# A change to a kernel

A Trainium2 kernel in Tile for eight cores. Each change is traced through the code before it is run; then its result is given, and at the end why.

## The reference

~~~python
import numpy as np
import jax
import jax.numpy as jnp
def _softmax(x, axis=-1):
    return jax.nn.softmax(x, axis=axis)
def _gelu(x):
    return jax.nn.gelu(x, approximate=True)
def _silu(x):
    return jax.nn.silu(x)
def _sigmoid(x):
    return jax.nn.sigmoid(x)
def _layernorm(x, axis=-1, eps=1e-05):
    m = jnp.mean(x, axis=axis, keepdims=True)
    v = jnp.var(x, axis=axis, keepdims=True)
    return (x - m) / jnp.sqrt(v + eps)
def _scatter_add(tgt, idx, src, axis=0):
    return tgt.at[idx].add(src)
def _segment_sum(src, seg, n):
    return jax.ops.segment_sum(src, seg, n)
kernel_name = 'mk_seq_postln_d1_jaxref_r8_2de4f1'
def setup_float32(seed: int=0):
    np.random.seed(seed)
    _w = jnp.asarray
    def _L0_attn_setup():
        import jax, jax.numpy as jnp
        import numpy as np
        B, S, D = (8, 512, 128)
        H, DK, DV, L = (8, 64, 64, 32)
        key = jax.random.key(0)
        ks = jax.random.split(key, 6)
        x = jax.random.normal(ks[0], (B, S, D), dtype=jnp.float32)
        sd = 1.0 / np.sqrt(D)
        Wq = jax.random.normal(ks[1], (D, H * DK), dtype=jnp.float32) * sd
        Wk = jax.random.normal(ks[2], (D, H * DK), dtype=jnp.float32) * sd
        Wv = jax.random.normal(ks[3], (D, H * DV), dtype=jnp.float32) * sd
        betas = jax.random.normal(ks[4], (1, H, 1, DV), dtype=jnp.float32)
        Wo = jax.random.normal(ks[5], (H * DV, D), dtype=jnp.float32) * (1.0 / np.sqrt(H * DV))
        return {'x': x, 'Wq': Wq, 'Wk': Wk, 'Wv': Wv, 'betas': betas, 'Wo': Wo}
    _L0_attn_in = _L0_attn_setup()
    def _L0_ffn_setup():
        import jax, jax.numpy as jnp
        import numpy as np
        B, S, H, F, E = (4, 256, 128, 512, 8)
        key = jax.random.key(0)
        ks = jax.random.split(key, 8)
        s = 1.0 / np.sqrt(H)
        sf = 1.0 / np.sqrt(F)
        return {'x': jax.random.normal(ks[0], (B, S, H), jnp.float32), 'wr': jax.random.uniform(ks[1], (H, E), jnp.float32, -s, s), 'br': jax.random.uniform(ks[2], (E,), jnp.float32, -s, s), 'w1': jax.random.uniform(ks[3], (E, H, F), jnp.float32, -s, s), 'b1': jax.random.uniform(ks[4], (E, F), jnp.float32, -s, s), 'w2': jax.random.uniform(ks[5], (E, F, H), jnp.float32, -sf, sf), 'b2': jax.random.uniform(ks[6], (E, H), jnp.float32, -sf, sf)}
    _L0_ffn_in = _L0_ffn_setup()
    _d = {'L0_attn_x': _L0_attn_in['x'], 'L0_attn_Wq': _L0_attn_in['Wq'], 'L0_attn_Wk': _L0_attn_in['Wk'], 'L0_attn_Wv': _L0_attn_in['Wv'], 'L0_attn_betas': _L0_attn_in['betas'], 'L0_attn_Wo': _L0_attn_in['Wo'], 'L0_ffn_wr': _L0_ffn_in['wr'], 'L0_ffn_br': _L0_ffn_in['br'], 'L0_ffn_w1': _L0_ffn_in['w1'], 'L0_ffn_b1': _L0_ffn_in['b1'], 'L0_ffn_w2': _L0_ffn_in['w2'], 'L0_ffn_b2': _L0_ffn_in['b2']}
    _x0 = _d['L0_attn_x']
    _d['L0_attn_x'] = jax.random.normal(jax.random.fold_in(jax.random.key(0), 1), (1, 2048, 128), dtype=_x0.dtype)
    del _x0
    return _d
def reference_float32(L0_attn_x, L0_attn_Wq, L0_attn_Wk, L0_attn_Wv, L0_attn_betas, L0_attn_Wo, L0_ffn_wr, L0_ffn_br, L0_ffn_w1, L0_ffn_b1, L0_ffn_w2, L0_ffn_b2):
    def _L0_attn_ref(x, Wq, Wk, Wv, betas, Wo):
        import jax, jax.numpy as jnp
        import numpy as np
        B, S, D = (8, 512, 128)
        H, DK, DV, L = (8, 64, 64, 32)
        b, s, d = x.shape
        n_seq = s // L
        xs = x.reshape(b, n_seq, L, d)
        def proj(W, dh):
            p = xs @ W
            return p.reshape(b, n_seq, L, H, dh).transpose(1, 0, 3, 2, 4)
        q = proj(Wq, DK)
        k = proj(Wk, DK)
        v = proj(Wv, DV)
        scale = 1.0 / np.sqrt(DK)
        gate = jax.nn.sigmoid(betas)
        mem0 = jnp.zeros((b, H, DK, DV), dtype=x.dtype)
        z0 = jnp.ones((b, H, DK, 1), dtype=x.dtype) / DK
        def step(carry, inp):
            mem, z = carry
            q_s, k_s, v_s = inp
            sq = jax.nn.elu(q_s) + 1.0
            att_mem = sq @ mem / (sq @ z)
            sk = jax.nn.elu(k_s) + 1.0
            mem = mem + jnp.einsum('bhlk,bhlv->bhkv', sk, v_s)
            z = z + sk.sum(axis=-2, keepdims=True).transpose(0, 1, 3, 2)
            att_dot = jax.nn.softmax(jnp.einsum('bhik,bhjk->bhij', q_s, k_s) * scale, axis=-1)
            att = att_dot @ v_s
            att = gate * att_mem + (1.0 - gate) * att
            return ((mem, z), att)
        _, outs = jax.lax.scan(step, (mem0, z0), (q, k, v))
        out = outs.transpose(1, 0, 3, 2, 4).reshape(b, s, H * DV)
        return out @ Wo
    def _L0_ffn_ref(x, wr, br, w1, b1, w2, b2):
        import jax, jax.numpy as jnp
        import numpy as np
        B, S, H, F, E = (4, 256, 128, 512, 8)
        scores = jnp.einsum('bsh,he->bse', x, wr) + br
        expert_id = jnp.argmax(scores, axis=-1)
        h = jnp.einsum('bsh,ehf->ebsf', x, w1) + b1[:, None, None, :]
        h = jax.nn.gelu(h, approximate=False)
        y = jnp.einsum('ebsf,efh->ebsh', h, w2) + b2[:, None, None, :]
        one_hot = jax.nn.one_hot(expert_id, E, dtype=x.dtype)
        out = jnp.einsum('ebsh,bse->bsh', y, one_hot)
        return out
    x = L0_attn_x
    x = _layernorm(x + _L0_attn_ref(x, L0_attn_Wq, L0_attn_Wk, L0_attn_Wv, L0_attn_betas, L0_attn_Wo), axis=-1)
    x = _layernorm(x + _L0_ffn_ref(x, L0_ffn_wr, L0_ffn_br, L0_ffn_w1, L0_ffn_b1, L0_ffn_w2, L0_ffn_b2), axis=-1)
    return x
_drawn_inputs = setup_float32
def setup_float32(seed=0):
    import zlib
    import numpy as np
    out = dict(_drawn_inputs(seed))
    spreads = {}
    factors = {'L0_ffn_b1': 3.144}
    for name, (base, spread) in spreads.items():
        noise = np.random.default_rng([zlib.crc32(name.encode()), seed]).standard_normal(out[name].shape)
        drawn = base * np.exp(spread * noise) if base else spread * noise
        out[name] = jnp.asarray(drawn.astype(out[name].dtype))
    for name, factor in factors.items():
        out[name] = (out[name] * factor).astype(out[name].dtype)
    return out
def setup_inputs():
    return {k: jnp.asarray(v).astype(jnp.bfloat16) for k, v in setup_float32(0).items()}
def reference(**inputs):
    out = reference_float32(**{k: v.astype(jnp.float32) for k, v in inputs.items()})
    return jax.tree.map(lambda v: v.astype(jnp.bfloat16), out)
~~~

## The kernel

This version passes the check below.

~~~python
import numpy as np
import ml_dtypes
import concourse.bass as bass
from concourse import mybir
BF = mybir.dt.bfloat16
F32 = mybir.dt.float32
U32 = mybir.dt.uint32
AF = mybir.ActivationFunctionType
ALU = mybir.AluOpType
AX = mybir.AxisListType
def input_shard_spec():
    return {"L0_attn_x": (None, ("core_a", "core_b", "hbm"), None)}
def _consts():
    p = np.arange(128)
    ident = np.eye(128, dtype=np.float32)
    cen = np.concatenate([ident - 1.0 / 128.0, np.zeros((128, 8), np.float32), np.full((128, 4), 1.0 / 128.0, np.float32)], axis=1)
    ktab = np.where(p[:, None, None] == p[None, None, :], np.arange(8, dtype=np.float32)[None, :, None], 99.0)
    ktab = np.broadcast_to(ktab, (128, 8, 128)).reshape(128, 1024)
    iota = np.broadcast_to(np.arange(128, dtype=np.float32)[None, :], (128, 128))
    z0 = np.zeros((128, 4, 65), np.float32)
    z0[:, :, 64] = 1.0 / 64.0
    win = np.zeros((128, 15, 128), np.float32)
    win[:, 8:] = ident[:, None, :]
    bf = ml_dtypes.bfloat16
    misc = np.concatenate([cen, z0.reshape(128, 260), iota], axis=1)
    return ident.astype(bf), misc.astype(bf), ktab.astype(bf), win.reshape(128, 1920).astype(bf)
def kernel(tc, ins, outs):
    nc = tc.nc
    x, out = ins["L0_attn_x"], outs[0]
    c_id, c_misc, c_k, c_win = _consts()
    d_id = nc.inline_tensor(c_id, name="cst_id")
    d_misc = nc.inline_tensor(c_misc, name="cst_misc")
    d_k = nc.inline_tensor(c_k, name="cst_k")
    d_win = nc.inline_tensor(c_win, name="cst_win")
    PE = nc.tensor
    V = nc.vector
    S = nc.scalar
    G = nc.gpsimd
    SY = nc.sync
    with tc.sbuf_pool(name="sb", bufs=1) as sb, tc.psum_pool(name="ps", bufs=1) as ps, tc.manual_schedule():
        PS = ps.tile([128, 4096], F32, offset=0, name="PS")
        def R(b, c0, n):
            return PS[:, b * 512 + c0:b * 512 + c0 + n]
        def RB(b, c0, n):
            return R(b, c0, n // 2).bitcast(BF)
        def R2(b, c0, n):
            return PS[:, b * 512:b * 512 + 1024].rearrange("p (r f) -> p r f", r=2)[:, :, c0:c0 + n]
        def T(shape, name, dt=BF):
            return sb.tile(shape, dt, name=name)
        def T2(shape, name, dt=BF):
            return [sb.tile(shape, dt, name=f"{name}{t}") for t in range(2)]
        xt = T([128, 2, 128], "xt")
        wq = T([128, 512], "wq")
        wk = T([128, 512], "wk")
        wv = T([128, 512], "wv")
        wo = T([128, 4, 128], "wo")
        bet = T([128, 4], "bet")
        wr = T([128, 8], "wr")
        brb = T([128, 8], "brb")
        w1 = T([128, 8, 512], "w1")
        w2 = T([128, 8, 512], "w2")
        b1p = T([128, 512], "b1p")
        b2p = T([128, 128], "b2p")
        idt = T([128, 128], "idt")
        misc = T([128, 528], "misc")
        ktab = T([128, 1024], "ktab")
        dg = T([128, 8, 128], "dg")
        ident = idt[:]
        cen = misc[:, 0:128]
        cmat = misc[:, 0:136]
        z0 = misc[:, 140:400]
        iota = misc[:, 400:528]
        SY.dma_start(out=xt[:], in_=x[0].rearrange("(t p) f -> p t f", p=128))
        S.dma_start(out=idt[:], in_=d_id[:, :])
        SY.dma_start(out=wk[:], in_=ins["L0_attn_Wk"][:, :])
        S.dma_start(out=wv[:], in_=ins["L0_attn_Wv"][:, :])
        SY.dma_start(out=wq[:], in_=ins["L0_attn_Wq"][:, :])
        SY.dma_start(out=bet[:], in_=ins["L0_attn_betas"][0, :, 0, :].rearrange("(c r) d -> (r d) c", r=2))
        SY.dma_start(out=wo[:], in_=ins["L0_attn_Wo"][:, :].rearrange("(c p) f -> p c f", p=128))
        SY.dma_start(out=wr[:], in_=ins["L0_ffn_wr"][:, :])
        SY.dma_start(out=misc[:], in_=d_misc[:, :])
        S.preload_act_table_set("natural_log_exp_and_others")
        inv = T([128, 128], "inv")
        zer = T([128, 260], "zer")
        vg = T2([128, 8, 65], "vg")
        V.memset(inv[:], 1.0 / 128.0)
        ones = T([128, 128], "ones")
        V.memset(ones[:], 1.0)
        V.memset(zer[:], 0.0)
        for t in range(2):
            V.memset(vg[t][:, :, 64:65], 1.0)
        pid = G.partition_id()
        G.dma_start(out=dg[:].rearrange("p a b -> p (a b)"), in_=d_win[:, bass.ds(pid * 128, 1024)])
        G.memset(b1p[:], 0.0)
        G.memset(b2p[:], 0.0)
        SY.dma_start(out=ktab[:], in_=d_k[:, :])
        SY.dma_start(out=brb[:], in_=ins["L0_ffn_br"][:].partition_broadcast(128))
        SY.dma_start(out=b1p[0:8, :], in_=ins["L0_ffn_b1"][:, :])
        SY.dma_start(out=b2p[0:8, :], in_=ins["L0_ffn_b2"][:, :])
        w1d = ins["L0_ffn_w1"][:, :, :].rearrange("e d f -> d e f")
        w2d = ins["L0_ffn_w2"][:, :, :].rearrange("e (p c) h -> p e (c h)", c=4)
        ones4 = ones[:].unsqueeze(1).to_broadcast([128, 4, 128])
        def fill(b, n):
            for _ in range(n):
                PE.matmul(R(b, 0, 512).rearrange("p (a f) -> p a f", a=4), inv[:], ones4, start=True, stop=True)
        def addone(b):
            PE.matmul(R(b, 0, 512).rearrange("p (a f) -> p a f", a=4), inv[:], ones4, start=True, stop=False, skip_group_check=True)
        TK = [slice(0, 128), slice(128, 256)]
        def f4(ap):
            return ap.rearrange("p (a f) -> p a f", a=4)
        fill(7, 3)
        addone(2)
        addone(3)
        for t in range(2):
            PE.transpose(RB(0, 64 * t, 128), xt[:, t, :], ident)
        xT = T([128, 256], "xT")
        V.tensor_copy(xT[:], RB(0, 0, 256))
        sk = T2([128, 512], "sk")
        ek = T2([128, 512], "ek")
        for t in range(2):
            PE.matmul(R(2 + t, 0, 512), xT[:, TK[t]], wk[:], start=False, stop=True, skip_group_check=True)
        for t in range(2):
            PE.matmul(R(4 + t, 0, 512), xT[:, TK[t]], wv[:], start=True, stop=True)
        def v3(t):
            return R(4 + t, 0, 512).rearrange("p (h d) -> p h d", h=8)
        for t in range(2):
            S.activation(ek[t][:], R(2 + t, 0, 512), AF.Exp, bias=-1.0)
            V.scalar_tensor_tensor(sk[t][:], ek[t][:], 1.0, R(2 + t, 0, 512), ALU.min, ALU.max)
        for t in range(2):
            S.activation(vg[t][:, :, 0:64], v3(t), AF.Copy)
        kT = T2([128, 4, 128], "kT")
        qT = T2([128, 4, 128], "qT")
        eq = T2([128, 4, 128], "eq")
        sqT = T2([128, 4, 128], "sqT")
        def proj_k(t):
            for pr in range(4):
                PE.matmul(R(1, pr * 128, 128), wk[:, pr * 128:pr * 128 + 128], xT[:, TK[t]], start=True, stop=True)
        def proj_q(t):
            addone(0)
            for pr in range(4):
                PE.matmul(R(0, pr * 128, 128), wq[:, pr * 128:pr * 128 + 128], xT[:, TK[t]], start=False, stop=(pr == 3), skip_group_check=True)
        def copy_k(t):
            S.activation(kT[t][:], f4(R(1, 0, 512)), AF.Copy)
        def copy_q(t):
            S.activation(qT[t][:], f4(R(0, 0, 512)), AF.Copy, bias=-1.0)
        def exp_q(t):
            S.activation(eq[t][:], f4(R(0, 0, 512)), AF.Exp, bias=-1.0)
        def sq(t):
            V.scalar_tensor_tensor(sqT[t][:], eq[t][:], 1.0, f4(R(0, 0, 512)), ALU.min, ALU.max)
        proj_k(0)
        proj_q(0)
        copy_k(0)
        copy_q(0)
        exp_q(0)
        gate = T([128, 4], "gate", F32)
        gat1 = T([128, 4], "gat1", F32)
        clo = T([128, 8], "clo")
        woT = T([128, 4, 128], "woT")
        wof = T([128, 4, 128], "wof", F32)
        wsm = T([128, 4, 9], "wsm", F32)
        ohf = T2([128, 8], "ohf", F32)
        woa = T2([128, 4, 136], "woa")
        wol = T2([128, 4, 8], "wol")
        def gates():
            S.activation(gate[:], bet[:], AF.Exp, scale=-1.0)
        def gates2():
            V.tensor_scalar(gate[:], gate[:], 1.0, None, ALU.add)
            V.reciprocal(gate[:], gate[:])
            V.tensor_scalar(gat1[:], gate[:], -1.0, 1.0, ALU.mult, ALU.add)
        def wo_tr():
            for c in range(4):
                PE.transpose(RB(7, 64 * c, 128), wo[:, c, :], ident)
            PE.matmul(R(6, 260, 8), cen, wr[:], start=True, stop=True)
        def wr_copy():
            V.tensor_copy(misc[:, 128:136], R(6, 260, 8))
            V.tensor_tensor(clo[:], R(6, 260, 8), misc[:, 128:136], ALU.subtract)
        def wo_copy():
            S.activation(woT[:], RB(7, 0, 512).rearrange("p (a f) -> p a f", a=4), AF.Copy)
        def wo_mul():
            for c in range(4):
                o = R(6, 272 + c * 16, 9)
                PE.matmul(o, woT[:, c, :], misc[:, 128:137], start=True, stop=False, skip_group_check=True)
                PE.matmul(o[:, 0:8], woT[:, c, :], clo[:], start=False, stop=True, skip_group_check=True)
        def wo_f():
            S.activation(wsm[:], R(6, 272, 64).rearrange("p (a f) -> p a f", a=4)[:, :, 0:9], AF.Copy)
        def wo_gate():
            G.tensor_tensor(wof[:], wo[:], wsm[:, :, 8:9].to_broadcast([128, 4, 128]), ALU.subtract)
            for k, gt in ((1, gat1), (0, gate)):
                gr = T([128, 4, 8], f"gr{k}", F32)
                G.tensor_tensor(woa[k][:, :, 0:128], wof[:], gt[:].unsqueeze(2).to_broadcast([128, 4, 128]), ALU.mult)
                G.tensor_tensor(gr[:], wsm[:, :, 0:8], gt[:].unsqueeze(2).to_broadcast([128, 4, 8]), ALU.mult)
                G.tensor_copy(woa[k][:, :, 128:136], gr[:])
                G.tensor_tensor(wol[k][:], gr[:], woa[k][:, :, 128:136], ALU.subtract)
        def hs(h):
            return slice(64 * (h % 2), 64 * (h % 2) + 64)
        def tot():
            for h in range(8):
                f = 65 * (h // 2)
                for t in range(2):
                    PE.matmul(R(6, f, 65)[hs(h), :], sk[t][:, h * 64:h * 64 + 64], vg[t][:, h, :], start=(t == 0), stop=(t == 1))
        def tot0():
            for h in range(8):
                PE.matmul(R(7, 65 * (h // 2), 65)[hs(h), :], sk[0][:, h * 64:h * 64 + 64], vg[0][:, h, :], start=True, stop=True)
        tb = T([128, 260], "tb")
        t0b = T([128, 4, 65], "t0b")
        every = T([128, 8, 260], "every")
        fin = T2([128, 128], "fin")
        allo = T2([128, 8, 128], "allo")
        def scores(t):
            for pr in range(4):
                for s in range(4):
                    for par in range(2):
                        r = slice(64 * par, 64 * par + 64)
                        q0 = slice(32 * s, 32 * s + 32)
                        PE.matmul(R(4 + par, 128 * t + 32 * pr, 32)[q0, :], qT[t][r, pr, q0], kT[t][r, pr, q0], start=True, stop=True)
        stb = T2([128, 4, 3, 65], "stb")
        sbk = (2, 0)
        def states(t):
            for s in (3, 2, 1):
                for h in range(8):
                    pr = h // 2
                    PE.matmul(R(sbk[t] + pr // 2, 195 * (pr % 2) + 65 * (s - 1), 65)[hs(h), :], sk[t][0:32 * s, h * 64:h * 64 + 64], vg[t][0:32 * s, h, :], start=True, stop=True)
        def copy_states(t, half, e):
            o = stb[t][:, 2 * half:2 * half + 2].rearrange("p a s f -> p (a s f)")
            i = R(sbk[t] + half, 0, 390)
            if e == "A":
                S.activation(o, i, AF.Copy)
            else:
                V.tensor_copy(o, i)
        mx = T2([128, 2, 4], "mx", F32)
        sd = T2([128, 2, 4, 32], "sd", F32)
        P = T2([128, 2, 4, 32], "P")
        Pn = T2([128, 2, 4, 32], "Pn")
        PT = T2([128, 2, 4, 32], "PT")
        sm = T2([128, 2, 4], "sm", F32)
        def sm_max(t):
            v = R2(4, 128 * t, 128).rearrange("p r (a k) -> p r a k", a=4)
            V.tensor_reduce(mx[t][:], v, AX.X, ALU.max)
            V.tensor_tensor(sd[t][:], v, mx[t][:].unsqueeze(3).to_broadcast([128, 2, 4, 32]), ALU.subtract)
        def sm_exp(t):
            S.activation(P[t][:], sd[t][:], AF.Exp, scale=0.125)
        def sm_sum(t):
            V.tensor_reduce(sm[t][:], P[t][:], AX.X, ALU.add)
            V.reciprocal(sm[t][:], sm[t][:])
        def sm_mul(t, e):
            e.tensor_tensor(Pn[t][:], P[t][:], sm[t][:].unsqueeze(3).to_broadcast([128, 2, 4, 32]), ALU.mult)
        def sm_tr(t):
            V.transpose(PT[t][:].rearrange("p r a k -> p (r a k)"), Pn[t][:].rearrange("p r a k -> p (r a k)"))
        asT = T2([128, 4, 4, 32], "asT")
        def seg_att(t):
            for h in range(8):
                for s in range(4):
                    r = slice(32 * s, 32 * s + 32)
                    PE.matmul(R(4 + s, 384 + 32 * (h // 2), 32)[hs(h), :], vg[t][r, h, 0:64], PT[t][r, h % 2, h // 2, :], start=True, stop=True)
        def copy_as(t):
            for half in range(2):
                i = PS[:, (4 + 2 * half) * 512:(6 + 2 * half) * 512].rearrange("p (s f) -> p s f", s=2)[:, :, 384:512].rearrange("p s (c q) -> p s c q", c=4)
                S.activation(asT[t][:, :, 2 * half:2 * half + 2].rearrange("p c s q -> p s c q"), i, AF.Copy)
        nbk = (2, 4)
        def nv(t, par, c0=0, n=260):
            return R(nbk[t] + par, c0, n)
        def mem_local(t):
            for par in range(2):
                r = slice(64 * par, 64 * par + 64)
                if t == 0:
                    PE.matmul(nv(t, par), sqT[t][r, 0, :], zer[r, :], start=True, stop=False, skip_group_check=True)
                else:
                    for pr in range(4):
                        PE.matmul(nv(t, par, 65 * pr, 65), sqT[t][r, pr, :], t0b[r, pr, :], start=(pr == 0), stop=False, skip_group_check=True)
            for pr in range(4):
                for s in (1, 2, 3):
                    for par in range(2):
                        r = slice(64 * par, 64 * par + 64)
                        q0 = slice(32 * s, 32 * s + 32)
                        PE.matmul(nv(t, par, 65 * pr, 65)[q0, :], sqT[t][r, pr, q0], stb[t][r, pr, s - 1, :], start=False, stop=False, skip_group_check=True)
        mp = T([128, 4, 65], "mp")
        def prior():
            PE.matmul(R(6, 0, 260), ident, z0, start=True, stop=False)
            for r8 in range(8):
                PE.matmul(R(6, 0, 260), dg[:, 7 - r8, :], every[:, r8, :], start=False, stop=(r8 == 7))
        def mem_prior(t):
            for pr in range(4):
                for par in range(2):
                    r = slice(64 * par, 64 * par + 64)
                    PE.matmul(nv(t, par, 65 * pr, 65), sqT[t][r, pr, :], mp[r, pr, :], start=False, stop=(pr == 3), skip_group_check=True)
        att = T2([128, 4, 2, 64], "att")
        rm = T2([128, 2, 4], "rm", F32)
        am = T2([128, 4, 128], "am")
        jk = T2([128, 128], "jk")
        var = T2([128, 1], "var", F32)
        rstd = T2([128, 1], "rstd", F32)
        lg = T2([128, 8], "lg", F32)
        x1 = T2([128, 128], "x1")
        m8 = T2([128, 8], "m8", F32)
        i8 = T2([128, 8], "i8", U32)
        fi = T2([128, 1], "fi", F32)
        D = T2([128, 1024], "D")
        oh = T2([128, 128], "oh")
        ohT = T2([128, 128], "ohT")
        xm = T2([128, 8, 128], "xm")
        def att_norm(t):
            v = R2(nbk[t], 0, 260).rearrange("p r (a k) -> p r a k", a=4)
            V.reciprocal(rm[t][:], v[:, :, :, 64])
            V.tensor_tensor(att[t][:].rearrange("p a r d -> p r a d"), v[:, :, :, 0:64], rm[t][:].unsqueeze(3).to_broadcast([128, 2, 4, 64]), ALU.mult)
        def rp(t):
            return R(7, 136 * t, 136)
        def proj_early(t):
            r = rp(t)
            PE.matmul(r, xT[:, TK[t]], cmat, start=True, stop=False, skip_group_check=True)
            PE.matmul(r[:, 128:136], xT[:, TK[t]], clo[:], start=False, stop=False, skip_group_check=True)
            for c in range(4):
                a = asT[t][:, c].rearrange("p s q -> p (s q)")
                PE.matmul(r, a, woa[1][:, c, :], start=False, stop=False, skip_group_check=True)
                PE.matmul(r[:, 128:136], a, wol[1][:, c, :], start=False, stop=False, skip_group_check=True)
        def att_tr(t):
            for c in range(4):
                PE.transpose(RB(6, 64 * c, 128), att[t][:, c].rearrange("p b d -> p (b d)"), ident)
        def copy_am(t):
            S.activation(am[t][:, 0:2], RB(6, 0, 256).rearrange("p (a f) -> p a f", a=2), AF.Copy)
            V.tensor_copy(am[t][:, 2:4], RB(6, 128, 256).rearrange("p (a f) -> p a f", a=2))
        def proj_late(t):
            for c in range(4):
                PE.matmul(rp(t), am[t][:, c, :], woa[0][:, c, :], start=False, stop=False, skip_group_check=True)
                PE.matmul(rp(t)[:, 128:136], am[t][:, c, :], wol[0][:, c, :], start=False, stop=(c == 3), skip_group_check=True)
        def norm1(t):
            S.activation(jk[t][:], rp(t)[:, 0:128], AF.Square, scale=float(128 ** -0.5), accum_out=var[t][:])
            S.activation(var[t][:], var[t][:], AF.Ln, bias=1e-5)
            S.activation(rstd[t][:], var[t][:], AF.Exp, scale=-0.5)
            S.activation(x1[t][:], rp(t)[:, 0:128], AF.Copy, scale=rstd[t][:])
        def rd_lg(t):
            V.scalar_tensor_tensor(lg[t][:], rp(t)[:, 128:136], rstd[t][:, 0:1], brb[:], ALU.mult, ALU.add)
        def rd_max(t):
            V.max(m8[t][:], lg[t][:])
        def rd_idx(t):
            V.max_index(i8[t][:], m8[t][:], lg[t][:])
        def rd_fi(t):
            V.tensor_copy(fi[t][:], i8[t][:, 0:1])
        def rd_D(t, i):
            V.tensor_scalar(D[t][:, 512 * i:512 * i + 512], ktab[:, 512 * i:512 * i + 512], fi[t][:, 0:1], None, ALU.is_equal)
        def rd_oh(t):
            V.tensor_scalar(oh[t][:], iota, fi[t][:, 0:1], None, ALU.is_equal)
            V.tensor_scalar(ohf[t][:], iota[:, 0:8], fi[t][:, 0:1], None, ALU.is_equal)
        xbk = (2, 0)
        def route_mm(t):
            for i in range(2):
                PE.matmul(R(xbk[t] + i, 0, 512), x1[t][:], D[t][:, 512 * i:512 * i + 512], start=True, stop=True)
            PE.matmul(R(7, 272, 128), oh[t][:], ident, start=True, stop=True)
        def copy_xm(t, i, e):
            o, p = xm[t][:, 4 * i:4 * i + 4, :], f4(R(xbk[t] + i, 0, 512))
            if e == "A":
                S.activation(o, p, AF.Copy)
            else:
                V.tensor_copy(o, p)
        def copy_oh(t):
            V.tensor_copy(ohT[t][:], R(7, 272, 128))
        w1v = w1[:].rearrange("p e (f c) -> p e c f", c=4)
        b1v = b1p[:].rearrange("p (f c) -> p c f", c=4)
        w2v = w2[:].rearrange("p e (c h) -> p e c h", c=4)
        g = T2([128, 4, 128], "g")
        hbk = (4, 6)
        def up(t, i):
            for k in range(2):
                fc = 2 * i + k
                o = R(hbk[t] + i, 128 * k, 128)
                for e in range(8):
                    PE.matmul(o, w1v[:, e, fc, :], xm[t][:, e, :], start=(e == 0), stop=False)
                PE.matmul(o, b1v[:, fc, :], ohT[t][:], start=False, stop=True)
        def gelu(t, i):
            S.activation(g[t][:, 2 * i:2 * i + 2, :], R(hbk[t] + i, 0, 256).rearrange("p (a f) -> p a f", a=2), AF.Gelu)
        ym = T2([128, 8, 128], "ym")
        ybk = (2, 0)
        def rs(t):
            return R(4 + t, 0, 128)
        def res(t):
            PE.matmul(rs(t), ident, x1[t][:], start=True, stop=False, skip_group_check=True)
            PE.matmul(rs(t), ohT[t][:], b2p[:], start=False, stop=False, skip_group_check=True)
        def down(t, e0, n):
            b, c = ybk[t] + e0 // 4, 128 * (e0 % 4)
            for fc in range(4):
                PE.matmul(R(b, c, 128 * n), g[t][:, fc, :], w2v[:, e0:e0 + n, fc, :], start=(fc == 0), stop=(fc == 3))
        def mask_v(t, e0, n):
            b, c = ybk[t] + e0 // 4, 128 * (e0 % 4)
            V.tensor_tensor(ym[t][:, e0:e0 + n, :], R(b, c, 128 * n).rearrange("p (a f) -> p a f", a=n), oh[t][:, e0:e0 + n].unsqueeze(2).to_broadcast([128, n, 128]), ALU.mult)
        def mask_s(t, e):
            S.activation(ym[t][:, e, :], R(ybk[t] + e // 4, 128 * (e % 4), 128), AF.Copy, scale=ohf[t][:, e:e + 1])
        def esum(t, e0, n):
            for k in range(e0, e0 + n):
                PE.matmul(rs(t), ident, ym[t][:, k, :], start=False, stop=(k == 7), skip_group_check=True)
        st6 = T2([128, 6], "st6", F32)
        mv = T2([128, 2], "mv", F32)
        lv = T2([128, 1], "lv", F32)
        r2 = T2([128, 1], "r2", F32)
        def norm2(t):
            V.bn_stats(st6[t][:], rs(t))
            V.bn_aggr(mv[t][:], st6[t][:])
            S.activation(lv[t][:], mv[t][:, 1:2], AF.Ln, bias=1e-5)
            S.activation(r2[t][:], lv[t][:], AF.Exp, scale=-0.5)
            V.tensor_scalar(fin[t][:], rs(t), mv[t][:, 0:1], r2[t][:, 0:1], ALU.subtract, ALU.mult)
        with tc.collective(replica_groups=[list(range(8))], shared_outs=[every[:], allo[0][:], allo[1][:]], sems=3) as cc:
            def gather(t):
                inc = cc.remote_dma_broadcast_einops(allo[t][:], fin[t][:], remote_sem=cc.sems[1 + t], repeat="R p f -> S p R f")
                cc.wait_inc(cc.sems[1 + t], inc, acquire=[allo[t][:]])
            def store(t):
                SY.dma_start(out=out[0].rearrange("(r u p) f -> p u r f", r=8, u=2, p=128)[:, t], in_=allo[t][:])
            wo_tr()
            gates()
            tot()
            tbi = V.tensor_copy(tb[:], R(6, 0, 260))
            inc = cc.remote_dma_broadcast_einops(every[:], tb[:], remote_sem=cc.sems[0], repeat="R p f -> S p R f")
            cc.wait_inc(cc.sems[0], inc, acquire=[every[:]])
            for di in (SY.dma_start(out=w1[:, 0:4], in_=w1d[:, 0:4]),
                       SY.dma_start(out=w1[:, 4:8], in_=w1d[:, 4:8]),
                       SY.dma_start(out=w2[:, 0:4], in_=w2d[:, 0:4]),
                       SY.dma_start(out=w2[:, 4:8], in_=w2d[:, 4:8])):
                tc.add_manual_dep(di.ins, tbi.ins.name, mybir.DependencyInfo(mybir.DependencyClass.Sync, mybir.DependencyReason.DATA), reason="after exchange")
            proj_k(1)
            scores(0)
            states(0)
            wo_copy()
            sm_max(0)
            wr_copy()
            copy_states(0, 0, "A")
            sm_exp(0)
            tot0()
            wo_mul()
            copy_states(0, 1, "A")
            sq(0)
            copy_k(1)
            sm_sum(0)
            gates2()
            proj_q(1)
            wo_f()
            wo_gate()
            sm_mul(0, V)
            copy_q(1)
            fill(1, 2)
            sm_tr(0)
            exp_q(1)
            mem_local(0)
            scores(1)
            sm_max(1)
            prior()
            S.activation(t0b[:], f4(R(7, 0, 260)), AF.Copy)
            seg_att(0)
            sm_exp(1)
            sq(1)
            V.tensor_copy(mp[:].rearrange("p a f -> p (a f)"), R(6, 0, 260))
            states(1)
            copy_as(0)
            mem_prior(0)
            sm_sum(1)
            copy_states(1, 0, "A")
            copy_states(1, 1, "A")
            att_norm(0)
            sm_mul(1, G)
            mem_local(1)
            proj_early(0)
            att_tr(0)
            copy_am(0)
            sm_tr(1)
            mem_prior(1)
            proj_late(0)
            seg_att(1)
            att_norm(1)
            norm1(0)
            fill(3, 2)
            rd_lg(0)
            rd_max(0)
            rd_idx(0)
            rd_fi(0)
            att_tr(1)
            copy_as(1)
            copy_am(1)
            rd_D(0, 0)
            rd_D(0, 1)
            rd_oh(0)
            proj_early(1)
            proj_late(1)
            route_mm(0)
            norm1(1)
            copy_xm(0, 0, "A")
            copy_xm(0, 1, "V")
            copy_oh(0)
            rd_lg(1)
            rd_max(1)
            rd_idx(1)
            rd_fi(1)
            rd_D(1, 0)
            rd_D(1, 1)
            rd_oh(1)
            S.preload_act_table_set("gelu_and_others")
            fill(0, 1)
            up(0, 0)
            gelu(0, 0)
            route_mm(1)
            copy_xm(1, 0, "A")
            copy_xm(1, 1, "V")
            copy_oh(1)
            up(0, 1)
            gelu(0, 1)
            up(1, 0)
            gelu(1, 0)
            up(1, 1)
            gelu(1, 1)
            S.preload_act_table_set("natural_log_exp_and_others")
            res(0)
            res(1)
            down(0, 0, 4)
            mask_v(0, 0, 4)
            down(0, 4, 4)
            mask_v(0, 4, 4)
            esum(0, 0, 4)
            down(1, 0, 4)
            mask_v(1, 0, 4)
            esum(0, 4, 4)
            norm2(0)
            gather(0)
            down(1, 4, 2)
            mask_v(1, 4, 2)
            esum(1, 0, 4)
            down(1, 6, 2)
            mask_v(1, 6, 1)
            mask_s(1, 7)
            esum(1, 4, 4)
            norm2(1)
            gather(1)
            store(0)
            store(1)
~~~

## The check

Each version is built for the chip and then run in the instruction-level simulator with its race detector on. The run must end, and the outputs must be finite and agree with the reference within bounds. A version can fail by a data race, a semaphore race, a deadlock, NaN or inf, wrong values, a read of memory that it has not written, or a refusal by the build. The simulator fills memory that was never written with NaN and refuses most reads of bytes that still belong to an earlier tile. Tile gives a tile its slot at its first write; tiles of one tag take their slots in the order in which the code first writes them, while other ready work may be reordered; a deadlock over slots is found when the kernel is built. The race detector takes semaphore waits and drains, with what follows from them, as order. Queue order serves between TensorE's matmuls and transposes, except in the row-tile case below; on another engine it does not order a compute instruction's write after an earlier compute instruction's read, whatever the distance. It also counts as data races, when nothing orders them, two engines on one PSUM bank and 32-partition quadrant, reads included; two matmuls from different row tiles of one tiling mode into one bank and quadrant; and two Pool instructions in which different Q7 cores both read or both write the same 16 partitions, the cores being counted from each operand's start partition. A wait on an engine's compute instruction covers its earlier compute instructions. Most reads of SBUF or PSUM bytes last written under another tensor's name are refused, padding included.

## Change 1, to the kernel above

~~~diff
--- before.py
+++ after.py
@@ -152,27 +152,36 @@
         copy_k(0)
         copy_q(0)
         exp_q(0)
-        gate = T([128, 4], "gate", F32)
-        gat1 = T([128, 4], "gat1", F32)
+        gt2 = T([128, 2, 4], "gt2", F32)
+        gate = gt2[:, 0]
+        gat1 = gt2[:, 1]
         clo = T([128, 8], "clo")
         woT = T([128, 4, 128], "woT")
         wof = T([128, 4, 128], "wof", F32)
         wsm = T([128, 4, 9], "wsm", F32)
         ohf = T2([128, 8], "ohf", F32)
-        woa = T2([128, 4, 136], "woa")
-        wol = T2([128, 4, 8], "wol")
+        woat = T([128, 2, 4, 136], "woat")
+        wolt = T([128, 2, 4, 8], "wolt")
+        grt = T([128, 2, 4, 8], "grt", F32)
+        woa = [woat[:, 0], woat[:, 1]]
+        wol = [wolt[:, 0], wolt[:, 1]]
         def gates():
-            S.activation(gate[:], bet[:], AF.Exp, scale=-1.0)
-        def gates2():
-            V.tensor_scalar(gate[:], gate[:], 1.0, None, ALU.add)
-            V.reciprocal(gate[:], gate[:])
-            V.tensor_scalar(gat1[:], gate[:], -1.0, 1.0, ALU.mult, ALU.add)
+            S.activation(gate, bet[:], AF.Exp, scale=-1.0)
+        def gates2(i):
+            if i == 0:
+                V.tensor_scalar(gate, gate, 1.0, None, ALU.add)
+            elif i == 1:
+                V.reciprocal(gate, gate)
+            else:
+                V.tensor_scalar(gat1, gate, -1.0, 1.0, ALU.mult, ALU.add)
         def wo_tr():
             for c in range(4):
                 PE.transpose(RB(7, 64 * c, 128), wo[:, c, :], ident)
+        def wr_mm():
             PE.matmul(R(6, 260, 8), cen, wr[:], start=True, stop=True)
-        def wr_copy():
+        def wr_hi():
             V.tensor_copy(misc[:, 128:136], R(6, 260, 8))
+        def wr_lo():
             V.tensor_tensor(clo[:], R(6, 260, 8), misc[:, 128:136], ALU.subtract)
         def wo_copy():
             S.activation(woT[:], RB(7, 0, 512).rearrange("p (a f) -> p a f", a=4), AF.Copy)
@@ -185,12 +194,12 @@
             S.activation(wsm[:], R(6, 272, 64).rearrange("p (a f) -> p a f", a=4)[:, :, 0:9], AF.Copy)
         def wo_gate():
             G.tensor_tensor(wof[:], wo[:], wsm[:, :, 8:9].to_broadcast([128, 4, 128]), ALU.subtract)
-            for k, gt in ((1, gat1), (0, gate)):
-                gr = T([128, 4, 8], f"gr{k}", F32)
-                G.tensor_tensor(woa[k][:, :, 0:128], wof[:], gt[:].unsqueeze(2).to_broadcast([128, 4, 128]), ALU.mult)
-                G.tensor_tensor(gr[:], wsm[:, :, 0:8], gt[:].unsqueeze(2).to_broadcast([128, 4, 8]), ALU.mult)
-                G.tensor_copy(woa[k][:, :, 128:136], gr[:])
-                G.tensor_tensor(wol[k][:], gr[:], woa[k][:, :, 128:136], ALU.subtract)
+            G.tensor_tensor(woa[1][:, :, 0:128], wof[:], gat1.unsqueeze(2).to_broadcast([128, 4, 128]), ALU.mult)
+            for k in range(2):
+                G.tensor_tensor(grt[:, k], wsm[:, :, 0:8], gt2[:, k].unsqueeze(2).to_broadcast([128, 4, 8]), ALU.mult)
+            G.tensor_copy(woat[:, :, :, 128:136], grt[:])
+            G.tensor_tensor(wolt[:], grt[:], woat[:, :, :, 128:136], ALU.subtract)
+            G.tensor_tensor(woa[0][:, :, 0:128], wof[:], gate.unsqueeze(2).to_broadcast([128, 4, 128]), ALU.mult)
         def hs(h):
             return slice(64 * (h % 2), 64 * (h % 2) + 64)
         def tot():
@@ -236,11 +245,14 @@
         def sm_max(t):
             v = R2(4, 128 * t, 128).rearrange("p r (a k) -> p r a k", a=4)
             V.tensor_reduce(mx[t][:], v, AX.X, ALU.max)
+        def sm_sub(t):
+            v = R2(4, 128 * t, 128).rearrange("p r (a k) -> p r a k", a=4)
             V.tensor_tensor(sd[t][:], v, mx[t][:].unsqueeze(3).to_broadcast([128, 2, 4, 32]), ALU.subtract)
         def sm_exp(t):
             S.activation(P[t][:], sd[t][:], AF.Exp, scale=0.125)
         def sm_sum(t):
             V.tensor_reduce(sm[t][:], P[t][:], AX.X, ALU.add)
+        def sm_rec(t):
             V.reciprocal(sm[t][:], sm[t][:])
         def sm_mul(t, e):
             e.tensor_tensor(Pn[t][:], P[t][:], sm[t][:].unsqueeze(3).to_broadcast([128, 2, 4, 32]), ALU.mult)
@@ -252,8 +264,8 @@
                 for s in range(4):
                     r = slice(32 * s, 32 * s + 32)
                     PE.matmul(R(4 + s, 384 + 32 * (h // 2), 32)[hs(h), :], vg[t][r, h, 0:64], PT[t][r, h % 2, h // 2, :], start=True, stop=True)
-        def copy_as(t):
-            for half in range(2):
+        def copy_as(t, halves=(0, 1)):
+            for half in halves:
                 i = PS[:, (4 + 2 * half) * 512:(6 + 2 * half) * 512].rearrange("p (s f) -> p s f", s=2)[:, :, 384:512].rearrange("p s (c q) -> p s c q", c=4)
                 S.activation(asT[t][:, :, 2 * half:2 * half + 2].rearrange("p c s q -> p s c q"), i, AF.Copy)
         nbk = (2, 4)
@@ -298,9 +310,11 @@
         oh = T2([128, 128], "oh")
         ohT = T2([128, 128], "ohT")
         xm = T2([128, 8, 128], "xm")
-        def att_norm(t):
+        def att_rec(t):
             v = R2(nbk[t], 0, 260).rearrange("p r (a k) -> p r a k", a=4)
             V.reciprocal(rm[t][:], v[:, :, :, 64])
+        def att_mul(t):
+            v = R2(nbk[t], 0, 260).rearrange("p r (a k) -> p r a k", a=4)
             V.tensor_tensor(att[t][:].rearrange("p a r d -> p r a d"), v[:, :, :, 0:64], rm[t][:].unsqueeze(3).to_broadcast([128, 2, 4, 64]), ALU.mult)
         def rp(t):
             return R(7, 136 * t, 136)
@@ -315,17 +329,22 @@
         def att_tr(t):
             for c in range(4):
                 PE.transpose(RB(6, 64 * c, 128), att[t][:, c].rearrange("p b d -> p (b d)"), ident)
-        def copy_am(t):
-            S.activation(am[t][:, 0:2], RB(6, 0, 256).rearrange("p (a f) -> p a f", a=2), AF.Copy)
-            V.tensor_copy(am[t][:, 2:4], RB(6, 128, 256).rearrange("p (a f) -> p a f", a=2))
+        def copy_am(t, i, e):
+            o, p = am[t][:, 2 * i:2 * i + 2], RB(6, 128 * i, 256).rearrange("p (a f) -> p a f", a=2)
+            if e == "A":
+                S.activation(o, p, AF.Copy)
+            else:
+                V.tensor_copy(o, p)
         def proj_late(t):
             for c in range(4):
                 PE.matmul(rp(t), am[t][:, c, :], woa[0][:, c, :], start=False, stop=False, skip_group_check=True)
                 PE.matmul(rp(t)[:, 128:136], am[t][:, c, :], wol[0][:, c, :], start=False, stop=(c == 3), skip_group_check=True)
-        def norm1(t):
+        def n1_sq(t):
             S.activation(jk[t][:], rp(t)[:, 0:128], AF.Square, scale=float(128 ** -0.5), accum_out=var[t][:])
+        def n1_rs(t):
             S.activation(var[t][:], var[t][:], AF.Ln, bias=1e-5)
             S.activation(rstd[t][:], var[t][:], AF.Exp, scale=-0.5)
+        def n1_x(t):
             S.activation(x1[t][:], rp(t)[:, 0:128], AF.Copy, scale=rstd[t][:])
         def rd_lg(t):
             V.scalar_tensor_tensor(lg[t][:], rp(t)[:, 128:136], rstd[t][:, 0:1], brb[:], ALU.mult, ALU.add)
@@ -341,10 +360,10 @@
             V.tensor_scalar(oh[t][:], iota, fi[t][:, 0:1], None, ALU.is_equal)
             V.tensor_scalar(ohf[t][:], iota[:, 0:8], fi[t][:, 0:1], None, ALU.is_equal)
         xbk = (2, 0)
-        def route_mm(t):
-            for i in range(2):
-                PE.matmul(R(xbk[t] + i, 0, 512), x1[t][:], D[t][:, 512 * i:512 * i + 512], start=True, stop=True)
-            PE.matmul(R(7, 272, 128), oh[t][:], ident, start=True, stop=True)
+        def route_mm(t, i):
+            PE.matmul(R(xbk[t] + i, 0, 512), x1[t][:], D[t][:, 512 * i:512 * i + 512], start=True, stop=True)
+        def route_oh(t):
+            PE.matmul(R(6, 256, 128), oh[t][:], ident, start=True, stop=True)
         def copy_xm(t, i, e):
             o, p = xm[t][:, 4 * i:4 * i + 4, :], f4(R(xbk[t] + i, 0, 512))
             if e == "A":
@@ -352,7 +371,7 @@
             else:
                 V.tensor_copy(o, p)
         def copy_oh(t):
-            V.tensor_copy(ohT[t][:], R(7, 272, 128))
+            V.tensor_copy(ohT[t][:], R(6, 256, 128))
         w1v = w1[:].rearrange("p e (f c) -> p e c f", c=4)
         b1v = b1p[:].rearrange("p (f c) -> p c f", c=4)
         w2v = w2[:].rearrange("p e (c h) -> p e c h", c=4)
@@ -374,15 +393,19 @@
         def res(t):
             PE.matmul(rs(t), ident, x1[t][:], start=True, stop=False, skip_group_check=True)
             PE.matmul(rs(t), ohT[t][:], b2p[:], start=False, stop=False, skip_group_check=True)
+        def yloc(t, e):
+            if t == 1 and e >= 6:
+                return 6, 128 * (e - 6)
+            return ybk[t] + e // 4, 128 * (e % 4)
         def down(t, e0, n):
-            b, c = ybk[t] + e0 // 4, 128 * (e0 % 4)
+            b, c = yloc(t, e0)
             for fc in range(4):
                 PE.matmul(R(b, c, 128 * n), g[t][:, fc, :], w2v[:, e0:e0 + n, fc, :], start=(fc == 0), stop=(fc == 3))
         def mask_v(t, e0, n):
-            b, c = ybk[t] + e0 // 4, 128 * (e0 % 4)
+            b, c = yloc(t, e0)
             V.tensor_tensor(ym[t][:, e0:e0 + n, :], R(b, c, 128 * n).rearrange("p (a f) -> p a f", a=n), oh[t][:, e0:e0 + n].unsqueeze(2).to_broadcast([128, n, 128]), ALU.mult)
         def mask_s(t, e):
-            S.activation(ym[t][:, e, :], R(ybk[t] + e // 4, 128 * (e % 4), 128), AF.Copy, scale=ohf[t][:, e:e + 1])
+            S.activation(ym[t][:, e, :], R(*yloc(t, e), 128), AF.Copy, scale=ohf[t][:, e:e + 1])
         def esum(t, e0, n):
             for k in range(e0, e0 + n):
                 PE.matmul(rs(t), ident, ym[t][:, k, :], start=False, stop=(k == 7), skip_group_check=True)
@@ -390,11 +413,13 @@
         mv = T2([128, 2], "mv", F32)
         lv = T2([128, 1], "lv", F32)
         r2 = T2([128, 1], "r2", F32)
-        def norm2(t):
+        def n2_st(t):
             V.bn_stats(st6[t][:], rs(t))
             V.bn_aggr(mv[t][:], st6[t][:])
+        def n2_rs(t):
             S.activation(lv[t][:], mv[t][:, 1:2], AF.Ln, bias=1e-5)
             S.activation(r2[t][:], lv[t][:], AF.Exp, scale=-0.5)
+        def n2_out(t):
             V.tensor_scalar(fin[t][:], rs(t), mv[t][:, 0:1], r2[t][:, 0:1], ALU.subtract, ALU.mult)
         with tc.collective(replica_groups=[list(range(8))], shared_outs=[every[:], allo[0][:], allo[1][:]], sems=3) as cc:
             def gather(t):
@@ -413,87 +438,105 @@
                        SY.dma_start(out=w2[:, 0:4], in_=w2d[:, 0:4]),
                        SY.dma_start(out=w2[:, 4:8], in_=w2d[:, 4:8])):
                 tc.add_manual_dep(di.ins, tbi.ins.name, mybir.DependencyInfo(mybir.DependencyClass.Sync, mybir.DependencyReason.DATA), reason="after exchange")
+            wr_mm()
             proj_k(1)
             scores(0)
+            sm_max(0)
+            wr_hi()
+            gates2(0)
             states(0)
             wo_copy()
-            sm_max(0)
-            wr_copy()
+            sm_sub(0)
+            wr_lo()
+            gates2(1)
             copy_states(0, 0, "A")
+            tot0()
             sm_exp(0)
-            tot0()
+            sq(0)
             wo_mul()
             copy_states(0, 1, "A")
-            sq(0)
+            gates2(2)
+            sm_sum(0)
+            wo_f()
             copy_k(1)
-            sm_sum(0)
-            gates2()
+            wo_gate()
             proj_q(1)
-            wo_f()
-            wo_gate()
+            sm_rec(0)
             sm_mul(0, V)
             copy_q(1)
-            fill(1, 2)
+            prior()
+            exp_q(1)
             sm_tr(0)
-            exp_q(1)
-            mem_local(0)
             scores(1)
             sm_max(1)
-            prior()
             S.activation(t0b[:], f4(R(7, 0, 260)), AF.Copy)
+            mem_local(0)
+            sm_sub(1)
             seg_att(0)
+            V.tensor_copy(mp[:].rearrange("p a f -> p (a f)"), R(6, 0, 260))
             sm_exp(1)
             sq(1)
-            V.tensor_copy(mp[:].rearrange("p a f -> p (a f)"), R(6, 0, 260))
+            mem_prior(0)
+            copy_as(0)
+            att_rec(0)
+            sm_sum(1)
             states(1)
-            copy_as(0)
-            mem_prior(0)
-            sm_sum(1)
+            att_mul(0)
+            sm_rec(1)
+            proj_early(0)
+            sm_mul(1, G)
             copy_states(1, 0, "A")
             copy_states(1, 1, "A")
-            att_norm(0)
-            sm_mul(1, G)
+            att_tr(0)
+            copy_am(0, 0, "A")
+            copy_am(0, 1, "V")
+            sm_tr(1)
             mem_local(1)
-            proj_early(0)
-            att_tr(0)
-            copy_am(0)
-            sm_tr(1)
+            proj_late(0)
+            n1_sq(0)
             mem_prior(1)
-            proj_late(0)
             seg_att(1)
-            att_norm(1)
-            norm1(0)
-            fill(3, 2)
+            n1_rs(0)
+            att_rec(1)
             rd_lg(0)
+            n1_x(0)
+            att_mul(1)
+            copy_as(1)
             rd_max(0)
             rd_idx(0)
             rd_fi(0)
+            fill(3, 2)
             att_tr(1)
-            copy_as(1)
-            copy_am(1)
             rd_D(0, 0)
+            copy_am(1, 0, "A")
+            copy_am(1, 1, "A")
+            proj_early(1)
             rd_D(0, 1)
+            route_mm(0, 0)
             rd_oh(0)
-            proj_early(1)
-            proj_late(1)
-            route_mm(0)
-            norm1(1)
+            route_mm(0, 1)
+            route_oh(0)
             copy_xm(0, 0, "A")
             copy_xm(0, 1, "V")
+            proj_late(1)
             copy_oh(0)
+            n1_sq(1)
+            n1_rs(1)
+            up(0, 0)
             rd_lg(1)
+            n1_x(1)
             rd_max(1)
             rd_idx(1)
             rd_fi(1)
+            S.preload_act_table_set("gelu_and_others")
             rd_D(1, 0)
             rd_D(1, 1)
             rd_oh(1)
-            S.preload_act_table_set("gelu_and_others")
-            fill(0, 1)
-            up(0, 0)
+            route_mm(1, 0)
+            route_mm(1, 1)
+            route_oh(1)
+            copy_xm(1, 0, "V")
             gelu(0, 0)
-            route_mm(1)
-            copy_xm(1, 0, "A")
             copy_xm(1, 1, "V")
             copy_oh(1)
             up(0, 1)
@@ -511,18 +554,22 @@
             mask_v(0, 4, 4)
             esum(0, 0, 4)
             down(1, 0, 4)
+            esum(0, 4, 4)
+            n2_st(0)
+            n2_rs(0)
             mask_v(1, 0, 4)
-            esum(0, 4, 4)
-            norm2(0)
+            down(1, 4, 2)
+            n2_out(0)
             gather(0)
-            down(1, 4, 2)
             mask_v(1, 4, 2)
             esum(1, 0, 4)
             down(1, 6, 2)
             mask_v(1, 6, 1)
             mask_s(1, 7)
             esum(1, 4, 4)
-            norm2(1)
+            n2_st(1)
+            n2_rs(1)
+            n2_out(1)
             gather(1)
             store(0)
             store(1)
~~~

### Trace

1. The hunks in diff order.
 - Gates: `gate` and `gat1` become views of `gt2`; `woa` and `wol` become views of `woat` and `wolt`; `gr0`/`gr1` become `grt`. `gates2` splits in three, `wr_mm` leaves `wo_tr` (bank 6, columns 260-267), `wr_copy` splits.
 - `wo_gate`: per-gate Pool operations are merged over k.
 - `sm_max`, `sm_sum`, `att_norm`, `norm1` and `norm2` are split; `copy_as` takes halves; `copy_am` takes an engine.
 - `route_mm` takes an index; `route_oh` goes from bank 7 columns 272-399 to bank 6 columns 256-383, and `copy_oh` follows.
 - `yloc`: for t=1, experts 6 and 7 move from bank 1 to bank 6 columns 0-255.
 - The main sequence is reordered; `fill(1, 2)` and `fill(0, 1)` go.

2. Gates. `gates()` writes `gt2[:, 0]` whole, `gates2(0)` and `gates2(1)` rewrite it in place, and `gates2(2)` writes `gt2[:, 1]`. `wo_gate()` comes after `gates2(2)` and after `wo_f()`, so `gat1`, `gate` and `wsm` are all written before Pool reads them. Each view is `[128, 4]`, so `gate.unsqueeze(2).to_broadcast([128, 4, 128])` has its old shape.

3. Pool operands. `G.tensor_copy(woat[:, :, :, 128:136], grt[:])` is [128,2,4,8] on both sides: strides 544, 136, 1 against 32, 8, 1. That is three free dimensions, as in the vector engine's `[128, 2, 4, 64]` products, and 544 = 4*136, so the outer two even merge. `grt` is filled for k=0 and k=1 first. The subtraction into `wolt` reads only the high columns just written. All operands start at partition 0 over 128 partitions in SBUF, so each Q7 core meets its own 16 partitions. All of `woa[0]` columns 0-127 come from the last line, before `proj_late(0)`. No gap. The merged tiles have the sizes of the old ones, so space does not grow.

4. Bank 6, early part. `tot()` writes columns 0-259, `tb` copies them, then `wr_mm()` writes 260-267 with `start=True`. Does that start damage totals? The Trainium skill's PSUM page says a start clears bits, not data, and `tb` was read earlier anyway. `wr_hi` and `wr_lo` read 260-267 before `wo_mul`; `wo_mul` starts each c at 272+16c and at once accumulates its second matmul onto `o[:, 0:8]`, with no start in between. `wo_f` reads them before `prior()` starts on columns 0-259. `clo` is written by `wr_lo`, ahead of `wo_mul`. Closed.

5. Banks 7 and 0 to 3, early part. `wo_copy` reads bank 7 before `tot0` overwrites it; `t0b` reads it before `seg_att(0)` and `proj_early(0)`. In bank 0, `sq(0)` now precedes `proj_q(1)`, whose `addone(0)` would otherwise destroy q+1; `copy_q(1)`, `exp_q(1)` and `sq(1)` precede `states(1)`. In bank 1 `copy_k(1)` precedes `states(1)`; the removed `fill(1, 2)` had no reader. Banks 2 and 3: `states(0)`, both `copy_states(0, ...)`, then `mem_local(0)`, with a zero matmul as start for each parity, then `mem_prior(0)` with `start=False`. No other matmul enters those banks between, so the bits hold.

6. `prior()` is earlier: can PE wait on the exchange while the exchange waits on PE? The broadcast sends `tb`, which needs only `tot()`, issued before on every core. `every` needs the other cores' `tb`, not anything after `prior()`. `mp` is copied after `seg_att(0)`, which starts in bank 6 at columns 384-511 only; the sums at 0-259 are complete and their data stay. No cycle.

7. t=1 scores and memory. `scores(1)` writes banks 4 and 5, columns 128-255; `sm_max(1)` and `sm_sub(1)` read before `mem_local(1)` rewrites 0-259. `copy_as(0)` reads 384-511 before it too. For `mem_local(1)` pr=0 starts, pr=1..3 write clear columns, then segments s=1..3 add, then `mem_prior(1)` adds. `proj_late(0)` lies between, in bank 7. `t0b` and both `copy_states(1, ...)` precede. Good.

8. Are there row-tile clashes now that `mem_prior(1)` stands directly before `seg_att(1)`? `mem_prior(1)` puts rows 0-63 into bank 4 and rows 64-127 into bank 5; `seg_att(1)` puts rows 0-31 into bank 4 and rows 32-63 into bank 5, columns 384 on. Formerly `proj_late(0)`, over 128 rows, separated them. The check counts different row tiles of one tiling mode; 64-row against 32-row operands are two modes, and the bytes are disjoint. Within `seg_att`, segment s always goes to bank 4+s, and within `mem_prior` parity fixes the bank. By the stated rule this is no race, though it is the closest new pair. The Trainium skill likewise speaks of row tiles of one tiling mode in its measured collision.

9. Bank 7 accumulation. `proj_early(0)` starts at columns 0-135; up to `proj_late(0)` PE does `att_tr(0)` in bank 6 and `mem_local(1)` in banks 4 and 5. `seg_att(1)` starts in bank 7 only after `proj_late(0)` ended; data survive for `rd_lg(0)` and `n1_x(0)`. `proj_early(1)` starts at 136; until `proj_late(1)` come `route_mm(0, 0)`, `route_mm(0, 1)` and `route_oh(0)`. Had `route_oh(0)` stayed in bank 7, its start would clear the open group's bits; its new place is bank 6, 256-383. `proj_late(1)` therefore adds onto set bits.

10. Bank 6, later part. `att_tr(0)` comes after the `mp` copy and `copy_as(0)`. `att_tr(1)` comes after `copy_as(1)`. `copy_am(1, ...)` reads 0-255 as bf16 pairs before anything reuses them; `route_oh(0)` touches 256-383 only. `copy_oh(0)` precedes `route_oh(1)`, and `copy_oh(1)` precedes `up(1, 0)`. `gelu(1, 0)` reads before `down(1, 6, 2)` starts at columns 0-255. `yloc(1, 6)` is (6, 0) and `yloc(1, 7)` is (6, 128); `mask_v(1, 6, 1)` and `mask_s(1, 7)` read exactly those. `yloc(1, 4)` is (1, 0), and t=0 gives banks 2 and 3 as before.

11. Routing and FFN. `route_mm(0, 0)` follows `rd_D(0, 0)` and `n1_x(0)`; `route_mm(0, 1)` follows `rd_D(0, 1)`. `up(0, 0)` follows `copy_oh(0)` and both `copy_xm(0, ...)`, and enters bank 4 after `att_mul(1)` and `copy_as(1)`. `up(1, 1)` writes bank 7 after `rd_lg(1)` and `n1_x(1)`. `res(0)` and `res(1)` enter banks 4 and 5 after `gelu(0, 0)` and `gelu(0, 1)`, and no later start falls there.

12. Activation tables. The gelu preload is now after `n1_x(1)`; the last Ln and Exp of that phase are in `n1_rs(1)`, before it. `copy_xm(1, 0, "V")` keeps ScalarE clear. `n2_rs` follows the second preload. No function meets the wrong set.

13. Tail. `n2_st`, `n2_rs`, `n2_out` keep order per t; `rs(0)` is complete at `esum(0, 4, 4)` before `n2_st(0)`. `gather(0)` follows `n2_out(0)`; `down(1, 4, 2)` works in bank 1. Increments and waits of `cc.sems` are unaltered.

14. Cross-engine accesses to one bank, as `n1_x(0)` on ScalarE and `rd_lg(0)` on VectorE in bank 7, lie in one tile `PS`, whose same-bank pairs Tile serializes; all dependencies point backwards in the written order, so the new order makes no cycle.

15. Forecast. No fault was found. The riskiest new access is `route_oh(0)` inside the open bank 7 group, closed by `PE.matmul(R(6, 256, 128), oh[t][:], ident, start=True, stop=True)`, which is in bank 6. The pair of step 8 carries the remaining doubt. A pass is expected.

Verdict before the run: it passes the check (chance of passing: 85 in 100).

### Result

The version passed the check.

## Why change 1 passed

A near version gave wrong values:

~~~text
AssertionError: relative error 9.886040e-01 > 2e-2
assert 0.9886040404836892 < 0.02
~~~

From that version to this one:

~~~diff
--- before.py
+++ after.py
@@ -364,5 +364,5 @@
             PE.matmul(R(xbk[t] + i, 0, 512), x1[t][:], D[t][:, 512 * i:512 * i + 512], start=True, stop=True)
         def route_oh(t):
-            PE.matmul(R(7, 272, 128), oh[t][:], ident, start=True, stop=True)
+            PE.matmul(R(6, 256, 128), oh[t][:], ident, start=True, stop=True)
         def copy_xm(t, i, e):
             o, p = xm[t][:, 4 * i:4 * i + 4, :], f4(R(xbk[t] + i, 0, 512))
@@ -372,5 +372,5 @@
                 V.tensor_copy(o, p)
         def copy_oh(t):
-            V.tensor_copy(ohT[t][:], R(7, 272, 128))
+            V.tensor_copy(ohT[t][:], R(6, 256, 128))
         w1v = w1[:].rearrange("p e (f c) -> p e c f", c=4)
         b1v = b1p[:].rearrange("p (f c) -> p c f", c=4)
~~~

The change could most easily have broken at token tile 1's group in bank 7. `proj_early(1)` opens it with `start=True` at columns 136-271, and `proj_late(1)` adds the `woa[0]` and `wol[0]` terms with `start=False`. The new order puts `route_oh(0)` between them; in the first kernel the routing matmuls came after `proj_late(1)`.

By the PSUM page of the Trainium skill, a starting matmul clears the written bits of the whole 2 KiB bank in the quadrants it writes, and a later matmul without start overwrites where the bit is clear.

The line that keeps the sum is `PE.matmul(R(6, 256, 128), oh[t][:], ident, start=True, stop=True)`: the start falls in bank 6. There `copy_oh` reads columns 256-383, and no group is open: `prior()` is finished and copied to `mp`, and the transposes of `att_tr(1)` do not accumulate.

The near version differs only in `R(7, 272, 128)`, in both lines. Columns 272-399 are disjoint from 136-271, yet the start clears the open group's bits. The first `proj_late(1)` matmul then replaces the centred input and the gated local attention instead of adding to them. Token tile 1's norm and its expert choice are computed from the remainder, which fits the finite relative error of 0.9886 against 2e-2.

The trace in hindsight. Step 9 decided it: it named the open group, the start between its halves and the clearing of the bits had `route_oh(0)` stayed in bank 7. The near version's run confirms that. Step 1 records the move from bank 7 columns 272-399 to bank 6 columns 256-383 correctly; both are 128 columns wide. Step 14's "the new order makes no cycle" is borne out by the run ending. The doubt left in step 8, `mem_prior(1)` directly before `seg_att(1)`, is settled for the check, which reported no race; for the chip it stays open. Step 1 overstates one hunk: of the Pool operations in `wo_gate` only the copy and the subtraction are merged over k, while the four products stay one per gate. The "now" in step 5 (`sq(0)` before `proj_q(1)`) and in step 12 (the gelu preload after the norm of tile 1) describes orders that the first kernel already had. None of this touches the verdict.

To carry over. When a reorder puts a matmul with `start=True` between the halves of an open accumulation, compare banks and quadrants, not columns: on trn2 the start clears the bits of the whole bank in the quadrants it writes.
